# Finer-grained semaphore waits at the start of the shared expert's down projection on the tensor engine

A Trainium2 kernel in raw Bass, reviewed for correctness before it was run.

## The reference

~~~python
import numpy as np
import jax
import jax.numpy as jnp
def _softmax(x, axis=-1):
    return jax.nn.softmax(x, axis=axis)
def _gelu(x):
    return jax.nn.gelu(x, approximate=True)
def _silu(x):
    return jax.nn.silu(x)
def _sigmoid(x):
    return jax.nn.sigmoid(x)
def _layernorm(x, axis=-1, eps=1e-05):
    m = jnp.mean(x, axis=axis, keepdims=True)
    v = jnp.var(x, axis=axis, keepdims=True)
    return (x - m) / jnp.sqrt(v + eps)
def _scatter_add(tgt, idx, src, axis=0):
    return tgt.at[idx].add(src)
def _segment_sum(src, seg, n):
    return jax.ops.segment_sum(src, seg, n)
kernel_name = 'mk_prb_d1_jaxref_r8_0ba156'
def setup_inputs(seed: int=0):
    np.random.seed(seed)
    _w = jnp.asarray
    def _L0_attn_setup():
        import jax, jax.numpy as jnp
        import numpy as np
        B, S, D = (4, 512, 256)
        IDENTITY_WEIGHT = 0.5
        ROT_DIM = D // 2
        def _layernorm(x, gamma, beta, eps=1e-05):
            mu = jnp.mean(x, axis=-1, keepdims=True)
            var = jnp.var(x, axis=-1, keepdims=True)
            return (x - mu) * jax.lax.rsqrt(var + eps) * gamma + beta
        def _rotary(t, rot_dim, theta=10000.0):
            seq = t.shape[-2]
            inv_freq = 1.0 / theta ** (jnp.arange(0, rot_dim, 2, dtype=jnp.float32) / rot_dim)
            freqs = jnp.arange(seq, dtype=jnp.float32)[:, None] * inv_freq[None, :]
            freqs = jnp.repeat(freqs, 2, axis=-1)
            cos, sin = (jnp.cos(freqs), jnp.sin(freqs))
            t_rot, t_pass = (t[..., :rot_dim], t[..., rot_dim:])
            x1, x2 = (t_rot[..., 0::2], t_rot[..., 1::2])
            rot_half = jnp.stack([-x2, x1], axis=-1).reshape(t_rot.shape)
            return jnp.concatenate([t_rot * cos + rot_half * sin, t_pass], axis=-1)
        def _cos_sim(x):
            return x / jnp.linalg.norm(x, axis=-1, keepdims=True)
        key = jax.random.key(seed)
        ks = jax.random.split(key, 3)
        scale = 0.02
        return {'X': jax.random.normal(ks[0], (B, S, D), jnp.float32), 'W_in': jax.random.normal(ks[1], (D, 3 * D), jnp.float32) * scale, 'b_in': jnp.zeros((3 * D,), jnp.float32), 'W_out': jax.random.normal(ks[2], (D, D), jnp.float32) * scale, 'b_out': jnp.zeros((D,), jnp.float32), 'gamma': jnp.ones((D,), jnp.float32), 'beta': jnp.zeros((D,), jnp.float32)}
    _L0_attn_in = _L0_attn_setup()
    def _L0_ffn_setup():
        import jax, jax.numpy as jnp
        import numpy as np
        B, S, H = (1, 256, 256)
        E, K, I = (16, 4, 176)
        IS = 352
        CAP = 128
        key = jax.random.key(seed)
        ks = jax.random.split(key, 8)
        sc = 0.02
        return {'hidden_states': jax.random.normal(ks[0], (B, S, H), jnp.float32), 'gate_w': jax.random.normal(ks[1], (E, H), jnp.float32) * sc, 'w_gate': jax.random.normal(ks[2], (E, H, I), jnp.float32) * sc, 'w_up': jax.random.normal(ks[3], (E, H, I), jnp.float32) * sc, 'w_down': jax.random.normal(ks[4], (E, I, H), jnp.float32) * sc, 'sw_gate': jax.random.normal(ks[5], (H, IS), jnp.float32) * sc, 'sw_up': jax.random.normal(ks[6], (H, IS), jnp.float32) * sc, 'sw_down': jax.random.normal(ks[7], (IS, H), jnp.float32) * sc}
    _L0_ffn_in = _L0_ffn_setup()
    _d = {'L0_attn_X': _L0_attn_in['X'], 'L0_attn_W_in': _L0_attn_in['W_in'], 'L0_attn_b_in': _L0_attn_in['b_in'], 'L0_attn_W_out': _L0_attn_in['W_out'], 'L0_attn_b_out': _L0_attn_in['b_out'], 'L0_attn_gamma': _L0_attn_in['gamma'], 'L0_attn_beta': _L0_attn_in['beta'], 'L0_ffn_gate_w': _L0_ffn_in['gate_w'], 'L0_ffn_w_gate': _L0_ffn_in['w_gate'], 'L0_ffn_w_up': _L0_ffn_in['w_up'], 'L0_ffn_w_down': _L0_ffn_in['w_down'], 'L0_ffn_sw_gate': _L0_ffn_in['sw_gate'], 'L0_ffn_sw_up': _L0_ffn_in['sw_up'], 'L0_ffn_sw_down': _L0_ffn_in['sw_down']}
    _x0 = _d['L0_attn_X']
    _d['L0_attn_X'] = jax.random.normal(jax.random.fold_in(jax.random.key(seed), 1), (2, 1024, 256), dtype=_x0.dtype)
    del _x0
    return _d
def reference(L0_attn_X, L0_attn_W_in, L0_attn_b_in, L0_attn_W_out, L0_attn_b_out, L0_attn_gamma, L0_attn_beta, L0_ffn_gate_w, L0_ffn_w_gate, L0_ffn_w_up, L0_ffn_w_down, L0_ffn_sw_gate, L0_ffn_sw_up, L0_ffn_sw_down):
    def _L0_attn_ref(X, W_in, b_in, W_out, b_out, gamma, beta):
        import jax, jax.numpy as jnp
        import numpy as np
        B, S, D = (4, 512, 256)
        IDENTITY_WEIGHT = 0.5
        ROT_DIM = D // 2
        def _layernorm(x, gamma, beta, eps=1e-05):
            mu = jnp.mean(x, axis=-1, keepdims=True)
            var = jnp.var(x, axis=-1, keepdims=True)
            return (x - mu) * jax.lax.rsqrt(var + eps) * gamma + beta
        def _rotary(t, rot_dim, theta=10000.0):
            seq = t.shape[-2]
            inv_freq = 1.0 / theta ** (jnp.arange(0, rot_dim, 2, dtype=jnp.float32) / rot_dim)
            freqs = jnp.arange(seq, dtype=jnp.float32)[:, None] * inv_freq[None, :]
            freqs = jnp.repeat(freqs, 2, axis=-1)
            cos, sin = (jnp.cos(freqs), jnp.sin(freqs))
            t_rot, t_pass = (t[..., :rot_dim], t[..., rot_dim:])
            x1, x2 = (t_rot[..., 0::2], t_rot[..., 1::2])
            rot_half = jnp.stack([-x2, x1], axis=-1).reshape(t_rot.shape)
            return jnp.concatenate([t_rot * cos + rot_half * sin, t_pass], axis=-1)
        def _cos_sim(x):
            return x / jnp.linalg.norm(x, axis=-1, keepdims=True)
        Xn = _layernorm(X, gamma, beta)
        QKV = Xn @ W_in + b_in
        Q, K, V = jnp.split(QKV, 3, axis=-1)
        K = _rotary(K, ROT_DIM)
        V = _rotary(V, ROT_DIM)
        A = jnp.sum(_cos_sim(K) * _cos_sim(V), axis=-2)
        A = (1.0 - IDENTITY_WEIGHT) * A + IDENTITY_WEIGHT
        Y = A[:, None, :] * Q
        Y = Y @ W_out + b_out
        return Y + X
    def _L0_ffn_ref(hidden_states, gate_w, w_gate, w_up, w_down, sw_gate, sw_up, sw_down):
        import jax, jax.numpy as jnp
        import numpy as np
        B, S, H = (1, 256, 256)
        E, K, I = (16, 4, 176)
        IS = 352
        CAP = 128
        b, s, h = hidden_states.shape
        x = hidden_states.reshape(-1, h)
        T = x.shape[0]
        scores = jax.nn.softmax(x @ gate_w.T, axis=-1)
        topk_w, topk_i = jax.lax.top_k(scores, K)
        topk_w = topk_w / (topk_w.sum(-1, keepdims=True) + 1e-20)
        flat_i = topk_i.reshape(-1)
        flat_w = topk_w.reshape(-1)
        order = jnp.argsort(flat_i)
        se = flat_i[order]
        counts = jax.ops.segment_sum(jnp.ones_like(flat_i), flat_i, num_segments=E)
        starts = jnp.cumsum(counts) - counts
        rank = jnp.arange(T * K) - starts[se]
        tok = order // K
        slot = jnp.where(rank < CAP, rank, CAP)
        buf = jnp.full((E, CAP + 1), T, dtype=jnp.int32).at[se, slot].set(tok)[:, :CAP]
        wbuf = jnp.zeros((E, CAP + 1), x.dtype).at[se, slot].set(flat_w[order])[:, :CAP]
        xpad = jnp.concatenate([x, jnp.zeros((1, h), x.dtype)], axis=0)
        xg = xpad[buf]
        gact = jax.nn.silu(jnp.einsum('ech,ehi->eci', xg, w_gate))
        mid = gact * jnp.einsum('ech,ehi->eci', xg, w_up)
        eout = jnp.einsum('eci,eih->ech', mid, w_down) * wbuf[..., None]
        y = jnp.zeros((T + 1, h), x.dtype).at[buf.reshape(-1)].add(eout.reshape(-1, h))[:T]
        shared = jax.nn.silu(x @ sw_gate) * (x @ sw_up) @ sw_down
        return (y + shared).reshape(b, s, h)
    x = L0_attn_X
    xn = _layernorm(x, axis=-1)
    x = x + _L0_attn_ref(xn, L0_attn_W_in, L0_attn_b_in, L0_attn_W_out, L0_attn_b_out, L0_attn_gamma, L0_attn_beta) + _L0_ffn_ref(xn, L0_ffn_gate_w, L0_ffn_w_gate, L0_ffn_w_up, L0_ffn_w_down, L0_ffn_sw_gate, L0_ffn_sw_up, L0_ffn_sw_down)
    return x
_drawn_inputs = setup_inputs
def setup_inputs(seed=0):
    import zlib
    import numpy as np
    out = dict(_drawn_inputs(seed))
    spreads = {'L0_attn_b_in': (0.0, 0.623),
     'L0_attn_b_out': (0.0, 0.518),
     'L0_attn_gamma': (1.0, 0.6),
     'L0_attn_beta': (0.0, 2.0)}
    factors = {'L0_ffn_gate_w': 8.0,
     'L0_ffn_w_gate': 8.0,
     'L0_ffn_w_up': 8.0,
     'L0_ffn_w_down': 8.0,
     'L0_ffn_sw_gate': 5.763,
     'L0_ffn_sw_up': 5.702,
     'L0_ffn_sw_down': 5.69}
    for name, (base, spread) in spreads.items():
        noise = np.random.default_rng([zlib.crc32(name.encode()), seed]).standard_normal(out[name].shape)
        drawn = base * np.exp(spread * noise) if base else spread * noise
        out[name] = jnp.asarray(drawn.astype(out[name].dtype))
    for name, factor in factors.items():
        out[name] = (out[name] * factor).astype(out[name].dtype)
    return out
~~~

## The kernel before

This version passed the check below.

Parts that the change does not touch are left out, as marked.

~~~python
from contextlib import ExitStack
import concourse.bass as bass
from concourse import mybir
P = 128
TOKENS, D, BATCH = 2048, 256, 2
TILES = TOKENS // P
G = 4
GROUPS = TILES // G
GROUPS_B = GROUPS // BATCH
TILES_B = TILES // BATCH
DC = D // P
ROT = D // 2
HALF = ROT // 2
E, TOP, CAP = 16, 4, 128
I = 176
I2 = I - P
UP2 = 64
GU = 2 * P + UP2 + I2
KVR = 2 * D + E
IS = 352
SC = [P, P, IS - 2 * P]
ROW = D + E
SLOT_A, SLOT_B = 8, 16
EPS = 1e-5
WARM_UP = 7
GAP_PAIR = (0, 4, 0)
MIX_BANK = (6, 7, 6, 7, 6, 7, 6, 7, 4, 5, 0, 1, 2, 3, 4, 5)
MIX_FIRST = ((), (0, 1), (2,), (3,))
MIX_LAST = ((4,), (5,), (6,), (7,))
MIX_CHUNK = ((8, 9), (10, 11), (12, 13, 14, 15))
# ... lines 31 to 35 left out
ALU = mybir.AluOpType
ACT = mybir.ActivationFunctionType
AX = mybir.AxisListType
C_ID = 0
C_TRI = C_ID + P
C_EXP = C_TRI + P
C_ASEL = C_EXP + E
C_I16 = C_ASEL + SLOT_A
C_TOK = C_I16 + E
C_SPARE = C_TOK + TILES
C_ROW = C_SPARE + 1
C_ALL = C_ROW + 2
def layer(nc, x, w_in, bias, wq_t, w_out, gb, w_gu, w_dn, sw_g, sw_u, sw_d,
          trig, consts, out):
    ctx = ExitStack()
    with ctx:
        def sb(name, shape, dt=F32):
            return ctx.enter_context(nc.sbuf_tensor(name, shape, dt))
        def sem(name):
            return ctx.enter_context(nc.semaphore(name))
        def sems(name, n):
            return [sem(f"{name}{i}") for i in range(n)]
        rows = nc.dram_tensor("rows", (TOKENS + CAP, ROW), F32, kind="Internal").ap()
        ysum = nc.dram_tensor("ysum", (TOKENS + CAP, D), F32, kind="Internal").ap()
# ... lines 60 to 147 left out
        bank = [ctx.enter_context(nc.psum_tensor(f"bank{i}", [P, 512], F32)) for i in range(8)]
# ... lines 149 to 179 left out
        xn_in, y_in, out_sent = sem("xn_in"), sems("y_in", GROUPS), sems("out_sent", GROUPS + 1)
        sh_done, sg_done, sm_done, hi_m, lo_m, dn_done, kept = (
            sem(n) for n in ("sh_done", "sg_done", "sm_done", "hi_m", "lo_m", "dn_done", "kept"))
        att_done, half_done, ot_pool, ot_dve = sem("att_done"), sem("half_done"), sem("ot_pool"), sem("ot_dve")
        x_v = x.rearrange("b (t p) d -> p (b t) d", p=P)
# ... lines 185 to 502 left out
        def _(dve):
# ... lines 504 to 636 left out
            def shared_mid(g, c, pair):
                n, k, q = SC[c], c % 2, g * 3 + c
                if not (isinstance(g, int) and q < 2):
                    dve.wait_ge(lo_m, q - 1 if c else q)
                dve.wait_ge(sg_done, q + 1)
                nc.vector.tensor_tensor(smid[0:n, k, :], sg[0:n, k, :], bank[pair + 1][0:n, :], ALU.mult).then_inc(sm_done, 1)
            def shared_lo(g, c):
                n, k, q = SC[c], c % 2, g * 3 + c
                dve.wait_ge(hi_m, q + 1)
                nc.vector.tensor_tensor(smid_s[0:n, c, 1, :], smid[0:n, k, :], f(smid_s[0:n, c, 0, :]), ALU.subtract).then_inc(lo_m, 1)
            def keep(g, pair):
                dve.wait_ge(xn_in, 16 * g + 16)
# ... lines 649 to 665 left out
            link(nc.vector.tensor_scalar(ra_i[:, :, :], rank_i[:, :, :], 4, None, ALU.logical_shift_right))
            link(nc.vector.tensor_copy(ra[:, :, :], ra_i[:, :, :]))
            dve.wait_ge(x_saved, 16)
            nc.vector.tensor_tensor(oa[:, :, :, :], ra[:, :, :].unsqueeze(2).to_broadcast([P, TILES, SLOT_A, E]),
                                    iota_b[:, 0:SLOT_A, :].unsqueeze(1).to_broadcast([P, TILES, SLOT_A, E]),
                                    ALU.is_equal).then_inc(onehot_done, 1)
            link(nc.vector.tensor_scalar(rb_i[:, :, :], rank_i[:, :, :], SLOT_B - 1, None, ALU.bitwise_and))
            link(nc.vector.tensor_copy(rb[:, :, :], rb_i[:, :, :]))
            nc.vector.tensor_tensor(ob[:, :, :, :], rb[:, :, :].unsqueeze(2).to_broadcast([P, TILES, SLOT_B, E]),
                                    iota_b[:, :, :].unsqueeze(1).to_broadcast([P, TILES, SLOT_B, E]),
                                    ALU.is_equal).then_inc(onehot_done, 1)
            shared_mid(0, 0, GAP_PAIR[0])
            dve.wait_ge(exp_done, 1)
            link(nc.vector.tensor_reduce(zsum[:, :], ex[:, :, :], axis=AX.X, op=ALU.add))
            link(nc.vector.tensor_tensor(em[:, :, :], ex[:, :, :], mask16[:, :, :], ALU.mult))
            link(nc.vector.tensor_reduce(esum[:, :], em[:, :, :], axis=AX.X, op=ALU.add))
            link(nc.vector.scalar_tensor_tensor(esum[:, :], zsum[:, :], 1e-20, esum[:, :], ALU.mult, ALU.add))
            link(nc.vector.reciprocal(einv[:, :], esum[:, :]))
            nc.vector.tensor_tensor(wd[:, :, :], em[:, :, :], einv[:, :].unsqueeze(2).to_broadcast([P, TILES, E]), ALU.mult).then_inc(wd_done, 1)
            dve.wait_ge(table_done, 1)
            link(nc.vector.tensor_tensor(diag[:, :, :], bank[6][:, 0:E * SLOT_B].rearrange("p (b e) -> p b e", e=E),
                                         cst[:, C_EXP:C_EXP + E].unsqueeze(1).to_broadcast([P, SLOT_B, E]), ALU.mult))
            link(nc.vector.tensor_reduce(tb[:, :], diag[:, :, :], axis=AX.X, op=ALU.add))
            nc.vector.tensor_tensor(spread[:, :, :], tb[:, :].unsqueeze(1).to_broadcast([P, SLOT_A, SLOT_B]),
                                    cst[:, C_ASEL:C_ASEL + SLOT_A].unsqueeze(2).to_broadcast([P, SLOT_A, SLOT_B]), ALU.mult).then_inc(spread_done, 1)
            shared_lo(0, 0)
            dve.wait_ge(acol_done, 1)
            link(nc.vector.tensor_copy(acol[:, :], bank[2][:, 384:384 + BATCH * DC]))
            nc.vector.tensor_copy(bq3[:, :, :], bank[2][:, 392:392 + DC * 3].rearrange("p (c k) -> p c k", c=DC)).then_inc(aw_done, 1)
            dve.wait_ge(mix_in, 32)
            for b in range(BATCH):
                for c in range(DC):
                    nc.vector.tensor_scalar(aw[:, b, c, :], wo[:, c, :], acol[:, b * DC + c:b * DC + c + 1], None, ALU.mult).then_inc(aw_done, 1)
            dve.wait_ge(slot_done, 1)
            link(nc.vector.tensor_copy(slot_v[:, :], bank[6][:, 256:256 + E]))
            link(nc.vector.tensor_scalar(slot_e[:, :], slot_v[:, :], 0.0, cst[:, C_SPARE:C_SPARE + 1], ALU.is_equal, ALU.mult))
            link(nc.vector.tensor_tensor(slot_f[:, :], slot_v[:, :], slot_e[:, :], ALU.add))
            nc.vector.tensor_scalar(idx[:, :], slot_f[:, :], -1.0, None, ALU.add).then_inc(idx_done, 1)
            shared_mid(0, 1, GAP_PAIR[1])
            shared_lo(0, 1)
            shared_mid(0, 2, GAP_PAIR[2])
            shared_lo(0, 2)
            for b in range(BATCH):
                for c in range(DC):
                    dve.wait_ge(m_hi, b * DC + c + 1)
                    nc.vector.scalar_tensor_tensor(m_s[:, b, c, 1, :], bank[2 + b * DC + c][:, 0:D], gam[:, c:c + 1], f(m_s[:, b, c, 0, :]),
                                                   ALU.mult, ALU.subtract).then_inc(m_lo, 1)
            keep(0, 0)
            def gated(e, k):
                if not (isinstance(e, int) and e < 2):
                    dve.wait_ge(d_done, e - 1)
                dve.wait_ge(silu_done, 2 * e + 2)
                nc.vector.tensor_tensor(mid[:, k, 0, :], sil[:, k, 0, :], bank[k][:, P:2 * P], ALU.mult).then_inc(mid_done, 1)
                nc.vector.tensor_tensor(mid[0:I2, k, 1, :], sil[0:I2, k, 1, :], bank[k][UP2:UP2 + I2, 2 * P:3 * P], ALU.mult).then_inc(mid_done, 1)
            def weigh(eh, j, first):
                e = eh * G + j
                if not first:
                    dve.wait_ge(scat_done, 16 * (e - G + 1))
                dve.wait_ge(d_done, e + 1)
                nc.vector.tensor_scalar(eo[:, j, :], bank[2 + j % 2][:, 0:D], xg[:, j, bass.ds(D + e, 1)], None, ALU.mult).then_inc(eo_done, 1)
            def mix(t):
                dve.wait_ge(kept, 2 * (t // G) + 2)
                dve.wait_ge(att_done, t + 1)
                nc.vector.scalar_tensor_tensor(sh[:, t, :], bank[MIX_BANK[t]][:, 0:D], s2[:, t:t + 1], sh[:, t, :], ALU.mult, ALU.add).then_inc(half_done, 1)
            def moe_body(h, first=False, second=False, last=False):
                for j in range(G):
                    e = h * G + j
                    early = first or (second and j == 0)
                    gated(e, j % 2)
                    if not (first and j == 0):
                        weigh(h + (j - 1) // G, (j - 1) % G, early)
                    if first and j == 0:
                        dve.wait_ge(c3_chain, 2)
                        nc.vector.scalar_tensor_tensor(c3[:, :, :], bank[7][0:3, :].rearrange("p (b n) -> p b n", b=BATCH), cst[0:3, C_ROW:C_ROW + 1],
                                                       c3u[:, :, :], ALU.mult, ALU.add).then_inc(c3_done, 1)
                    for t in MIX_FIRST[j] if first else MIX_LAST[j] if last else ():
                        mix(t)
                    if not first and not last:
                        if j < 3:
                            shared_mid(h, j, 6)
                            shared_lo(h, j)
                        else:
                            keep(h, 6)
            moe_body(0, first=True)
            moe_body(1, second=True)
            with dve.Fori(2, E // G - 1) as h:
                moe_body(h)
            moe_body(E // G - 1, last=True)
            weigh(E // G - 1, G - 1, False)
            def add_y(g):
                dve.wait_ge(y_in[g], 16)
                for j in (1, 3):
                    t = g * G + j
                    dve.wait_ge(half_done, t + 1)
                    nc.vector.tensor_tensor(sh[:, t, :], sh[:, t, :], yin[g][:, j, :], ALU.add).then_inc(ot_dve, 1)
            last_g = GROUPS - 1
            for c in range(3):
                shared_mid(last_g, c, 6)
                shared_lo(last_g, c)
                for t in MIX_CHUNK[c]:
                    if t < last_g * G:
                        mix(t)
            for g in range(last_g):
                add_y(g)
            for j in range(G):
                t = last_g * G + j
                dve.wait_ge(yx_done, j // 2 + 1)
                dve.wait_ge(att_done, t + 1)
                nc.vector.scalar_tensor_tensor(sh[:, t, :], bank[MIX_BANK[t]][:, 0:D], s2[:, t:t + 1], xn[:, j, :], ALU.mult, ALU.add).then_inc(half_done, 1)
            for q in range(2):
                t = last_g * G + 2 * q
                dve.wait_ge(half_done, t + 2)
                dve.wait_ge(dn_done, 2 * last_g + q + 1)
                nc.vector.tensor_tensor(sh[:, t:t + 2, :], sh[:, t:t + 2, :], bank[6 + q][:, :].rearrange("p (j n) -> p j n", j=2), ALU.add).then_inc(kept, 1)
        @block.tensor
        def _(pe):
            ident = cst[:, C_ID:C_ID + P]
            pe.wait_ge(zero_set, 1)
            for _ in range(WARM_UP):
                nc.tensor.matmul(bank[6][:, 0:ROW], zero[:, 0:P], zero[:, :], start=True, stop=True)
            def turn(g, j, first):
                t = g * G + j
                pe.wait_ge(norm_done, t + 1)
                if not (first and j < 2):
                    pe.wait_ge(lo_done, t - 1)
                for c in range(DC):
                    last = nc.tensor.transpose(bank[4 + j % 2][:, c * P:(c + 1) * P], xn[:, j, c * P:(c + 1) * P], ident)
                last.then_inc(t_done, 1)
            def turn_rows(g):
                pe.wait_ge(i3_ready, min(2 * g + 2, 6))
                if g == 1:
                    pe.wait_ge(prep_done, 4)
                if g >= 2:
                    pe.wait_ge(ib_done, g - 1)
                for j in range(G):
                    last = nc.tensor.transpose(bank[2 + g % 2][0:3, j * P:(j + 1) * P], i3[:, g * G + j, :], ident)
                last.then_inc(ibt_done, 1)
            def keys(g, j, first):
                t = g * G + j
                if not (first and j < 2):
                    pe.wait_ge(sq_done, 2 * t - 2)
                pe.wait_ge(lo_done, t + 1)
                if first and j == 0:
                    pe.wait_ge(prep_done, 3)
                halves = ((bank[j % 2][:, 0:D], slice(0, D)), (bank[6 + j % 2][:, 0:D + E], slice(D, KVR)))
                for dst, n in halves:
                    for c in range(DC):
                        mm3(dst, hl[:, j, 0, c, :], hl[:, j, 1, c, :], wkvr_s[:, c, 0, n], wkvr_s[:, c, 1, n], c == 0, False)
                if first and j == 0:
                    pe.wait_ge(ib_set, 1)
                if not first and j % 2 == 0:
                    pe.wait_ge(ib_in[j // 2], 16 * g)
                if first and j == 0:
                    pe.wait_ge(prep_done, 5)
                for dst, n in halves:
                    last = nc.tensor.matmul(dst, ib[:, j, :], b3[:, n], start=False, stop=True)
                last.then_inc(kv_done, 1)
            def body(g, first=False, last=False):
                for j in range(G):
                    if j < 2:
                        turn(g, j + 2, first)
                    elif not last:
                        turn(g + 1, j - 2, False)
                    keys(g, j, first)
                    if first and j == 2:
                        turn_rows(1)
                    if first and j == 3:
                        turn_rows(2)
                        turn_rows(3)
            pe.wait_ge(cst_in, 16)
            turn(0, 0, True)
            turn(0, 1, True)
            pe.wait_ge(ones_set, 4)
            pe.wait_ge(wi_in, 48)
            for c in range(DC):
                nc.tensor.matmul(bank[3][0:3, :], bet3[:, c, :], wi[:, c, D:3 * D], start=c == 0, stop=False)
            nc.tensor.matmul(bank[3][0:3, :], ones3[:, 0:3], bin_row[:, D:3 * D], start=False, stop=True).then_inc(pe_prep, 1)
            turn_rows(0)
            body(0, first=True)
            with pe.Fori(1, GROUPS - 1) as g:
                body(g)
            body(GROUPS - 1, last=True)
            pe.wait_ge(ib_done, GROUPS)
            for c in range(DC):
                for k in range(DC):
                    nc.tensor.matmul(bank[2][:, 392 + c * 3:395 + c * 3], wi[:, k, c * P:(c + 1) * P], bet3[:, k, :], start=k == 0, stop=False)
                nc.tensor.matmul(bank[2][:, 392 + c * 3:395 + c * 3], bin_row[:, c * P:(c + 1) * P], ones3[:, 0:3], start=False, stop=True)
            def shared(g, c, pair):
                n, q = SC[c], g * 3 + c
                if not isinstance(g, int) or g > 0:
                    pe.wait_ge(sm_done, q)
                if not (isinstance(g, int) and g == 0) and c == 0:
                    pe.wait_ge(kept, 2 * g)
                for w_s, dst in ((swg_s, bank[pair]), (swu_s, bank[pair + 1])):
                    for d in range(DC):
                        xr = xt_all[:, bass.ds(g * G, G), :, d, :]
                        last = mm3(dst[0:n, :].rearrange("p (t n) -> p t n", n=P), w_s[:, d, 0, c * P:c * P + n], w_s[:, d, 1, c * P:c * P + n],
                                   xr[:, :, 0, :], xr[:, :, 1, :], d == 0, d == DC - 1)
                last.then_inc(sh_done, 1)
            def shared_down(g, pair):
                pe.wait_ge(lo_m, g * 3 + 3)
                for j in range(G):
                    for c in range(3):
                        n = SC[c]
                        last = mm3(bank[pair + j // 2][:, j % 2 * D:(j % 2 + 1) * D], smid_s[0:n, c, 0, j * P:(j + 1) * P],
                                   smid_s[0:n, c, 1, j * P:(j + 1) * P], swd_s[0:n, c, 0, :], swd_s[0:n, c, 1, :], c == 0, c == 2)
                    if j % 2 == 1:
                        last.then_inc(dn_done, 1)
            for q in range(2):
                pe.wait_ge(xt_saved[q], 16)
            pe.wait_ge(sw_lo, 2)
            pe.wait_ge(sq_done, 2 * TILES)
            shared(0, 0, GAP_PAIR[0])
            pe.wait_ge(acc_done_t, TILES)
            for b in range(BATCH):
                last = nc.tensor.matmul(bank[2 + b][0:1, 0:D + ROT], one_col[:, :], acc[:, b, :], start=True, stop=True)
            last.then_inc(red_done, 1)
            pe.wait_ge(mask_done, 1)
            pe.wait_ge(const_done, 5)
            pe.wait_ge(sq_done, 2 * TILES)
            nc.tensor.matmul(bank[7][:, 0:TILES * E], tri16[:, :], mask16[:, :, :].rearrange("p t e -> p (t e)"), start=True, stop=False)
            for t in range(TILES - 1):
                n = TILES - 1 - t
                last = nc.tensor.matmul(bank[7][:, (t + 1) * E:TILES * E].rearrange("p (t e) -> p t e", e=E), one16[:, :],
                                        mask16[:, t:t + 1, :].to_broadcast([P, n, E]), start=False, stop=t == TILES - 2)
            last.then_inc(rank_done, 1)
            pe.wait_ge(arow_done, 3)
            for b in range(BATCH):
                for c in range(DC):
                    last = nc.tensor.matmul(bank[2][:, 384 + b * DC + c:385 + b * DC + c], arow[0:1, b, c * P:(c + 1) * P], ones3[0:1, 0:1],
                                            start=True, stop=True)
            last.then_inc(acol_done, 1)
            pe.wait_ge(lo_done, TILES)
            shared(0, 1, GAP_PAIR[1])
            pe.wait_ge(onehot_done, 2)
            pe.wait_ge(oa_done, 1)
            for t in range(TILES):
                last = nc.tensor.matmul(bank[6][:, 0:E * SLOT_B], oat[:, t, :, :].rearrange("p a e -> p (a e)"),
                                        ob[:, t, :, :].rearrange("p b e -> p (b e)"), start=t == 0, stop=t == TILES - 1)
            last.then_inc(table_done, 1)
            pe.wait_ge(sm_done, 1)
            shared(0, 2, GAP_PAIR[2])
            pe.wait_ge(spread_done, 1)
            nc.tensor.matmul(bank[6][:, 256:256 + E], spread[:, :, :].rearrange("p a b -> p (a b)"), exp16[:, :],
                             start=True, stop=True).then_inc(slot_done, 1)
            pe.wait_ge(aw_done, 1 + BATCH * DC)
            pe.wait_ge(mix_in, 32)
            for b in range(BATCH):
                for c in range(DC):
                    if b * DC + c == 2:
                        pe.wait_ge(sm_done, 2)
                    for k in range(DC):
                        last = nc.tensor.matmul(bank[2 + b * DC + c][:, 0:D], wqt[:, k, c * P:(c + 1) * P], aw[:, b, k, :], start=k == 0, stop=k == DC - 1)
                    last.then_inc(m_done, 1)
            pe.wait_ge(onehot_done, 1)
            for b in range(BATCH):
                for k in range(DC):
                    nc.tensor.matmul(bank[7][0:3, b * D:(b + 1) * D], bq3[:, k, :], aw[:, b, k, :], start=k == 0, stop=False)
                last = nc.tensor.matmul(bank[7][0:3, b * D:(b + 1) * D], ones3[:, 0:3], bout_row[:, :], start=False, stop=True)
            last.then_inc(c_done, 1)
            pe.wait_ge(sw_lo, 4)
            pe.wait_ge(sm_done, 3)
            shared_down(0, 0)
            def turn_rows_e(e, j, h):
                pe.wait_ge(gath[j], 16 * (h + 1))
                if not (isinstance(e, int) and e < 2):
                    pe.wait_ge(xgt_done, e - 1)
                for c in range(DC):
                    last = nc.tensor.transpose(bank[4 + j % 2][:, c * P:(c + 1) * P], xg[:, j, c * P:(c + 1) * P], ident)
                last.then_inc(xt_e, 1)
            def gate_up(e, j, h):
                k = j % 2
                pe.wait_ge(ew_in[j], 48 * (h + 1))
                if not (isinstance(e, int) and e < 2):
                    pe.wait_ge(mid_done, 2 * (e - 1))
                pe.wait_ge(xgt_done, e + 1)
                for q, (lo_, n) in enumerate(((0, P), (P, P), (2 * P, UP2 + I2))):
                    for c in range(DC):
                        last = nc.tensor.matmul(bank[k][0:n, q * P:(q + 1) * P], wgu[:, j, c, lo_:lo_ + n], xgt[:, k, c, :],
                                                start=c == 0, stop=c == DC - 1)
                last.then_inc(gu_done, 1)
            def down(e, j, first):
                k = j % 2
                pe.wait_ge(mid_done, 2 * e + 2)
                if not first:
                    pe.wait_ge(eo_done, e - 1)
                nc.tensor.matmul(bank[2 + k][:, 0:D], mid[:, k, 0, :], wdn[:, j, 0, :], start=True, stop=False)
                nc.tensor.matmul(bank[2 + k][:, 0:D], mid[0:I2, k, 1, :], wdn[0:I2, j, 1, :], start=False, stop=True).then_inc(d_done, 1)
            def moe_body(h, first=False, last=False):
                for j in range(G):
                    e = h * G + j
                    if not (last and j == G - 1):
                        turn_rows_e(e + 1, (j + 1) % G, h + (j + 1) // G)
                    gate_up(e, j, h)
                    if not (first and j == 0):
                        down(e - 1, (j - 1) % G, first and j <= 2)
                    if first and j == 1:
                        pe.wait_ge(idx_done, 1)
                        pe.wait_ge(c3_done, 1)
                    if last and j == 0:
                        pe.wait_ge(kept, 2 * GROUPS - 2)
                    for t in MIX_FIRST[j] if first else MIX_LAST[j] if last else ():
                        mixed(t)
                    if not first and not last:
                        if j < 3:
                            shared(h, j, 6)
                        else:
                            shared_down(h, 6)
            def mixed(t):
                b, dst = t // TILES_B, bank[MIX_BANK[t]][:, 0:D]
                if 2 <= t < 8:
                    pe.wait_ge(half_done, t - 1)
                if t >= 14:
                    pe.wait_ge(half_done, t - 5)
                for d in range(DC):
                    mm3(dst, xt_all[:, t, 0, d, :], xt_all[:, t, 1, d, :], m_s[:, b, d, 0, :], m_s[:, b, d, 1, :], d == 0, False)
                nc.tensor.matmul(dst, ib_all[:, t, :], c3[:, b, :], start=False, stop=True).then_inc(att_done, 1)
            for q in range(2):
                pe.wait_ge(xt_saved[q], 16 * TILES // 4)
            pe.wait_ge(m_lo, BATCH * DC)
            turn_rows_e(0, 0, 0)
            pe.wait_ge(kept, 2)
            moe_body(0, first=True)
            pe.wait_ge(half_done, G)
            with pe.Fori(1, E // G - 1) as h:
                moe_body(h)
            moe_body(E // G - 1, last=True)
            down(E - 1, G - 1, False)
            pe.wait_ge(half_done, 8)
            pe.wait_ge(mid_done, 2 * E)
            for c in range(3):
                shared(GROUPS - 1, c, 6)
                for t in MIX_CHUNK[c]:
                    if MIX_BANK[t] == 2:
                        pe.wait_ge(eo_done, E)
                    mixed(t)
            shared_down(GROUPS - 1, 6)
def kernel(L0_attn_X, L0_attn_W_in, L0_attn_b_in, L0_attn_W_out, L0_attn_b_out, L0_attn_gamma, L0_attn_beta,
           L0_ffn_gate_w, L0_ffn_w_gate, L0_ffn_w_up, L0_ffn_w_down, L0_ffn_sw_gate, L0_ffn_sw_up, L0_ffn_sw_down):
    import numpy as np
    import concourse.bacc as bacc
    from concourse.bass_utils import run_bass_kernel_spmd as run
    order = np.concatenate([np.arange(0, ROT, 2), np.arange(1, ROT, 2), np.arange(ROT, D)])
    w_in, b_in = np.asarray(L0_attn_W_in), np.asarray(L0_attn_b_in)
    cols = np.concatenate([order + k * D for k in range(3)])
    w_gate, w_up = np.asarray(L0_ffn_w_gate), np.asarray(L0_ffn_w_up)
    gap = np.zeros((E, D, UP2 - I2), np.float32)
    w_gu = np.concatenate([w_gate[:, :, :P], w_up[:, :, :P], w_gate[:, :, P:], gap, w_up[:, :, P:]], axis=2)
    seq = TOKENS // BATCH
    inv = (1.0 / np.float32(10000.0) ** (np.arange(0, ROT, 2, dtype=np.float32) / np.float32(ROT))).astype(np.float32)
    angle = (np.arange(seq, dtype=np.float32)[:, None] * inv[None, :]).astype(np.float64)
    cos, sin = np.cos(2 * angle) / 4, np.sin(2 * angle) / 4
    trig = np.concatenate([cos, -cos, -sin, -sin], axis=1).astype(np.float32)
    p = np.arange(P)
    consts = np.zeros((P, C_ALL), np.float32)
    consts[:, C_ID:C_ID + P] = np.eye(P)
    consts[:, C_TRI:C_TRI + P] = p[:, None] < p[None, :]
    consts[:, C_EXP:C_EXP + E] = (p[:, None] % E) == np.arange(E)[None, :]
    consts[:, C_ASEL:C_ASEL + SLOT_A] = (p[:, None] // E) == np.arange(SLOT_A)[None, :]
    consts[:, C_I16:C_I16 + E] = np.arange(E)[None, :]
    consts[:, C_TOK:C_TOK + TILES] = P * np.arange(TILES)[None, :] + p[:, None] + 1
    consts[:, C_SPARE] = TOKENS + 1 + p
    consts[0:3, C_ROW] = (0, 1, 0)
    consts[0:3, C_ROW + 1] = (1, -1, 1)
    ins = {
        "x": L0_attn_X, "w_in": np.concatenate([w_in[:, cols], np.asarray(L0_ffn_gate_w).T], axis=1),
        "bias": np.concatenate([b_in[cols], np.asarray(L0_attn_b_out)])[None, :], "wq_t": w_in[:, order].T,
        "w_out": np.asarray(L0_attn_W_out)[order, :],
        "gb": np.concatenate([np.asarray(a).reshape(DC, P).T for a in (L0_attn_gamma, L0_attn_beta)], axis=1),
        "w_gu": w_gu, "w_dn": L0_ffn_w_down,
        "sw_g": L0_ffn_sw_gate, "sw_u": L0_ffn_sw_up, "sw_d": L0_ffn_sw_down, "trig": trig, "consts": consts,
    }
    nc = bacc.Bacc("TRN2", target_bir_lowering=False, num_devices=1)
    arrays, args = {}, []
    for name, a in ins.items():
        a = np.ascontiguousarray(a)
        arrays[f"in_{name}"] = a
        args.append(nc.dram_tensor(f"in_{name}", a.shape, mybir.dt.from_np(a.dtype), kind="ExternalInput").ap())
    args.append(nc.dram_tensor("out", (BATCH, TOKENS // BATCH, D), F32, kind="ExternalOutput").ap())
    layer(nc, *args)
    r = run(nc, [arrays], core_ids=[0])
    return r.results[0]["out"]
~~~

## The change

The down projection of the shared expert contracts over three chunks of the intermediate dimension, each produced in turn as a high and a low part in `smid_s`. Instead of holding TensorE until all three chunks are ready, the first token tile now waits for each chunk just before it multiplies with it. The products of chunks 0 and 1 can then run while VectorE is still finishing chunk 2. The later tiles need no further waits, because the first tile has already waited for all three.

~~~diff
--- before.py
+++ after.py
@@ -862,12 +862,13 @@
                         last = mm3(dst[0:n, :].rearrange("p (t n) -> p t n", n=P), w_s[:, d, 0, c * P:c * P + n], w_s[:, d, 1, c * P:c * P + n],
                                    xr[:, :, 0, :], xr[:, :, 1, :], d == 0, d == DC - 1)
                 last.then_inc(sh_done, 1)
             def shared_down(g, pair):
-                pe.wait_ge(lo_m, g * 3 + 3)
                 for j in range(G):
                     for c in range(3):
                         n = SC[c]
+                        if j == 0:
+                            pe.wait_ge(lo_m, g * 3 + c + 1)
                         last = mm3(bank[pair + j // 2][:, j % 2 * D:(j % 2 + 1) * D], smid_s[0:n, c, 0, j * P:(j + 1) * P],
                                    smid_s[0:n, c, 1, j * P:(j + 1) * P], swd_s[0:n, c, 0, :], swd_s[0:n, c, 1, :], c == 0, c == 2)
                     if j % 2 == 1:
                         last.then_inc(dn_done, 1)
~~~

## The check

The check is the build for the chip, then a run in the instruction-level simulator with its race detector on. The run must end, and the outputs must be finite and agree with the reference within bounds. The ways it can end:

A. it passes
B. a data race: two accesses to the same memory (SBUF, PSUM or DRAM) that nothing orders, a PSUM bank conflict among them
C. a semaphore race: a wait that different increments can meet, or an increment or clear that is not ordered with a wait and can change what the wait sees
D. deadlock or hang: instructions wait on each other for ever, whether the build finds the cycle, the simulator stops, or the run times out
E. NaN or inf turns up in an output or on the way
F. wrong values: finite, but they differ from the reference by more than the check allows
G. a read of memory that was never written or still holds another tile's data, or an access out of bounds
H. the build refuses the kernel: no space, an operand or instruction that the hardware rules do not allow, or a check of the builder such as low-precision accumulation
I. the chip stops the program with an error

## The review, before the run

`shared_down` reads `smid_s` and writes `bank[pair]` (j = 0, 1) and `bank[pair + 1]` (j = 2, 3). The old wait, `lo_m >= g*3 + 3`, stood before all of it. Each resource it guarded needs a check.

**Operands in `smid_s`: safe.** `shared_lo(g, c)` waits on `hi_m` and then increments `lo_m`. All these increments come from VectorE in chunk order. `lo_m >= 3g + c + 1` therefore covers both halves of chunk c. For j > 0 all three waits have passed.

**Deadlock and counts: safe.** The new thresholds are no higher than the old one. The last is the same number, and `dn_done` still counts two per group.

**`bank[pair + 1]`: safe.** Its first write is at j = 2, after `lo_m >= 3g + 3`. `shared_mid(g, 2)`, which reads that bank, precedes that increment on VectorE.

**`bank[pair]`: the doubtful place.** `shared(g, 2, pair)` leaves chunk 2's gate pre-activation there. That code is not shown, but the reader has to be ScalarE: VectorE reads only `sg` and `bank[pair+1]`, and GpSimd cannot access PSUM. ScalarE turns the bank into `sg` and raises `sg_done`. The old wait ordered this read before the down projection through `sg_done` -> `shared_mid(g, 2)` -> `shared_lo(g, 2)` -> `lo_m = 3g + 3`. The new first wait, `3g + 1`, carries nothing about chunk 2.

- **Group 0.** The call is preceded by `pe.wait_ge(sm_done, 3)`. `shared_mid(0, 2)` waited on `sg_done >= 3`, so the ScalarE read is over. Safe.

- **Last group, g = 3.**
  - `shared(3, 2, 6)` waits for `sm_done >= 11`, then overwrites banks 6 and 7 and brings `sh_done` to 12. Only then can ScalarE read bank 6 for chunk 2.
  - TensorE next runs `mixed(12)` to `mixed(15)`. Their waits are `eo_done >= 16`, `half_done >= 9` and `half_done >= 10`. The last is met by `mix(9)`, which VectorE runs after chunk 0. None depends on chunk 2.
  - `shared_down(3, 6)` then waits for `lo_m >= 10`. This is already implied: `sm_done >= 11` came from `shared_mid(3, 1)`, which VectorE issues after `shared_lo(3, 0)`.
  - The c = 0 products of j = 0 write `bank[6][:, 0:256]`. The c = 1 wait, `lo_m >= 11`, is `shared_lo(3, 1)`, which still precedes `shared_mid(3, 2)`.
  - Both sets of products are unordered with ScalarE's read of `bank[6][0:96, :]`. Partitions 0-95 and columns 0-255 overlap.

- **Loop groups 1 and 2.**
  - At j = 3, `down(e - 1)` waits on `mid_done` for the expert gated at j = 2. VectorE issues that `gated` before `shared_mid(h, 2)`.
  - `gate_up` waits on `xgt_done`. Whether that covers ScalarE's chunk-2 read depends on hidden ScalarE order. The last group has no such wait.

The wait did two jobs: operand readiness and release of the gate bank. Only the first was kept.

**Consequences.** The four `mixed` tiles probably give ScalarE time to finish, so the values may come out right. That is timing and not an edge, and a detector that follows semaphores still sees an unordered write and read. The Trainium skill's page "PSUM — Partial Sum Buffer" says that a TensorE write and a ScalarE access to one bank and quadrant at once raise an error, with wrong data for the reader. If ScalarE is late, `sg` for the group's first two tiles becomes the activation of a partial down product.

Accumulation order, shapes, start/stop flags and `dn_done` placement are unchanged. Numerics and initialisation are otherwise as before. The added register-valued thresholds have the same form as existing ones.

The least trusted place is the first `mm3` of `shared_down` on bank 6, after `lo_m >= g*3 + 1`.

A 7%, B 86%, C 2%, D 1%, E 0.5%, F 2%, G 0.5%, H 0.5%, I 0.5%.

Forecast: B

## The result

The version failed with a data race.

~~~text
PsumBankConflict: PSUM bank conflict (core 0): Activation READ(bank6) and the earlier PE WRITE(bank6) both use PSUM bank 6, partitions 0-31, and nothing orders them: the earlier instruction is PE instruction #558 and engine Activation is only synchronized with PE instructions through #547. Two engines may not access one 2048-byte PSUM bank within the same 32-partition quadrant at the same time, reads included and whether or not their bytes overlap (here partitions 0-127 on PE and 0-95 on Activation): the bank is one single-ported RAM per partition and the hardware does not arbitrate. On trn2 the NEFF runs to completion and NRT reports TRAINIUM_NC_ERROR_TYPE_PSUM_COLLISION (NRT_EXEC_COMPLETED_WITH_ERR, code 1004), a colliding read can return corrupted data and a colliding Activation or DVE write is mostly dropped; measured for every pairing of a PE write, an Activation read or write and a DVE read or write in one block, clean across quadrants and across banks. Order the two with a semaphore wait, or put them on different banks. (neuron-cc's scheduler fences such pairs, in a pass concourse does not run; Tile serializes the accesses to each PSUM bank.)
Prior Instruction I-2674 :  PE Matmult wait:S[lo_m]>=R[PE_tmp_2593] out=[dt.float32@bank6_set:[[512, 128], [1, 256]]] in=[dt.float32r@swd_s_set:[[1536, 128], [1, 256]], dt.float32r@smid_s_set:[[3072, 128], [1, 128]]] start_tensor_calc=True stop_tensor_calc=False tile_size=(128, 128) tile_position=(0, 0) 
Current Instruction I-1108 : ACT Activation wait:S[sh_done]>=R[Activation_tmp_1105] out=[dt.float32@sg_set:[[1024, 96], [1, 512]]] in=[dt.float32@bank6_set:[[512, 96], [1, 512]], 0, 1, 0] func=ActivationFunctionType.Silu  update:S[sg_done]++1
~~~

## The repair

A later version passed the same check. Against the failing version:

~~~diff
--- before.py
+++ after.py
@@ -857,18 +857,19 @@
                 if not (isinstance(g, int) and g == 0) and c == 0:
                     pe.wait_ge(kept, 2 * g)
                 for w_s, dst in ((swg_s, bank[pair]), (swu_s, bank[pair + 1])):
                     for d in range(DC):
                         xr = xt_all[:, bass.ds(g * G, G), :, d, :]
                         last = mm3(dst[0:n, :].rearrange("p (t n) -> p t n", n=P), w_s[:, d, 0, c * P:c * P + n], w_s[:, d, 1, c * P:c * P + n],
                                    xr[:, :, 0, :], xr[:, :, 1, :], d == 0, d == DC - 1)
                 last.then_inc(sh_done, 1)
             def shared_down(g, pair):
+                pe.wait_ge(sg_done, g * 3 + 3)
                 for j in range(G):
                     for c in range(3):
                         n = SC[c]
                         if j == 0:
                             pe.wait_ge(lo_m, g * 3 + c + 1)
                         last = mm3(bank[pair + j // 2][:, j % 2 * D:(j % 2 + 1) * D], smid_s[0:n, c, 0, j * P:(j + 1) * P],
                                    smid_s[0:n, c, 1, j * P:(j + 1) * P], swd_s[0:n, c, 0, :], swd_s[0:n, c, 1, :], c == 0, c == 2)
                     if j % 2 == 1:
                         last.then_inc(dn_done, 1)
~~~

## Why

The fault is the removal of `pe.wait_ge(lo_m, g * 3 + 3)` from the head of `shared_down`. In its place, each chunk of tile j = 0 has its own `pe.wait_ge(lo_m, g * 3 + c + 1)`. These waits cover the operands in `smid_s`. They do not cover the destination, `bank[pair]`, until c = 2.

`shared(g, 2, pair)` leaves chunk 2's gate values in `bank[pair]`. ScalarE then reads them with a Silu into `sg`, as the tool's second instruction shows: 96 partitions, 512 columns, `in=...bank6_set`, `update:S[sg_done]++1`. The old wait ordered that read before the first down product along this chain:
- the Silu raises `sg_done`;
- `shared_mid(g, 2)` waits on it and raises `sm_done`;
- `shared_lo(g, 2)` follows on VectorE and brings `lo_m` to 3g + 3.

With the new wait the first product needs only `lo_m >= 3g + 1`, from `shared_lo(g, 0)`. For g > 0, `shared(g, 2, pair)` has already waited for `sm_done >= 3g + 2`. That count comes from `shared_mid(g, 1)`, which VectorE issues after `shared_lo(g, 0)`. The new first wait therefore adds no order between ScalarE's read of the gate bank and the product. The c = 1 wait, 3g + 2, is met by `shared_lo(g, 1)`, which also precedes `shared_mid(g, 2)` on VectorE.

The reported matmul is the first of j = 0, c = 0: `start_tensor_calc=True`, output columns 0-255 of bank 6, operands `smid_s` and `swd_s`. Its threshold is a register, `S[lo_m]>=R[PE_tmp_2593]`. The calls for group 0 and the last group use Python integers, so this one belongs to `shared_down(h, 6)` in the `Fori` loop, where h is 1 or 2. The message does not say which trip.

The numbers agree. At j = 3 TensorE issues, after the last matmul of `shared(h, 2, 6)`:
- two transposes;
- six matmuls of `gate_up`;
- two matmuls of `down`;
- the first down product, which is the eleventh instruction.

If the tool counts only transposes and matmuls, #547 is the matmul that raises `sh_done` for chunk 2 and #558 is the offender, 11 later. By the message, ScalarE is synchronized with TensorE only through #547, which would be the `sh_done` that the Silu waited for, and nothing orders the Silu with #558.

Group 0 is protected by `pe.wait_ge(sm_done, 3)` before its call. In the last group the same order is missing by reading, but the check stopped first, so that conflict was not run.

The repair is one line, `pe.wait_ge(sg_done, g * 3 + 3)`, before the j loop. Each chunk's Silu raises `sg_done` by one, on the reading instruction itself. The count 3g + 3 thus means that all three gate reads of group g have completed. This is a real order between the reader and the overwriting matmul, so it cures the race and does not merely silence the check. It cannot deadlock on its own TensorE order, because the `sh_done` that chunk 2's Silu needs is raised earlier on TensorE. `bank[pair + 1]` needs nothing more: its first write, at j = 2, follows the c = 2 wait and so follows VectorE's read. The per-chunk `lo_m` waits stay as they were and have no part in the cure.

The evidence does not settle whether the values were wrong. The message calls the TensorE write the earlier one, but no output comparison is shown. Whether the finer waits save time is not shown either.

## On a chip

It can do harm. The Trainium skill's page "PSUM — Partial Sum Buffer" says that a TensorE write and a ScalarE access to one bank and quadrant at once end in status 1004, with wrong data for the reader. By the code, a Silu that comes after the overwrite would also read partial down products as gate values without any collision; how often either would happen on a chip is not shown.

## The review in hindsight

The review chose the right letter and the right place: "the first `mm3` of `shared_down` on bank 6, after `lo_m >= g*3 + 1`". The deciding step was to treat the removed wait as doing two jobs. It traced the old chain from `sg_done` to `lo_m = 3g + 3`, and then found, for the last group, that 3g + 1 is already implied by the `sm_done` wait in `shared`. It also identified ScalarE as the hidden reader of `bank[pair]`, and the tool message confirms that.

One limit showed. The review worked its full case on the last group, and of groups 1 and 2 it said that they depend "on hidden ScalarE order". The tool reported the loop, as the register threshold shows. That caution was fair: the `xgt_done` count that `gate_up` needs at j = 3 comes from transposes issued at j = 2, before `shared(h, 2, 6)`, but where ScalarE handles it is in lines left out.

The remark that the four `mixed` tiles give ScalarE time applies only to the last group. In the loop only ten transposes and matmuls stand between the matmul that raises `sh_done` for chunk 2 and the first down product, so the guess that values may come out right had less support there.

## What to carry to other kernels

When a wait is split or lowered, list everything the old count implied, and not only the operand it is named after. A wait on the last product of a chain may also be the only thing that releases a PSUM bank which another engine is still reading. For each first write to a reused bank, name the last access on every other engine, then check that its completion is ordered before the write, for example by a count that this instruction itself raises, for which the writer waits directly or through a chain of waits that implies it. Check every call site on its own: here group 0 had a second wait that hid the loss, and the loop had none.
